# A change to a kernel

A Trainium2 kernel in raw Bass. Each change is traced through the code before it is run; then its result is given, and at the end why.

## The inputs

From the reference program:

~~~python
kernel_name = 'mk_gnn_preln_d2_gnn_r16_832a70'
~~~

The reference program's inputs, by name, type and shape:

~~~text
x: float32 [1250, 512]
src: int32 [21250]
dst: int32 [21250]
L0_gnn_W: float32 [512, 512]
L0_gnn_b_w: float32 [512]
L0_gnn_a: float32 [1024]
L0_gnn_b_a: float32 []
L1_gnn_gate_W: float32 [512, 4]
L1_gnn_gate_b: float32 [4]
L1_gnn_Wl: float32 [4, 2, 512, 512]
L1_gnn_bl: float32 [4, 2, 512]
L1_gnn_Wr: float32 [4, 2, 512, 512]
~~~

## The kernel

This version passes the check below. Parts that the changes do not touch are left out, as marked.

~~~python
from contextlib import ExitStack
import concourse.bass as bass
from concourse import mybir
F32 = mybir.dt.float32
F32R = mybir.dt.float32r
BF16 = mybir.dt.bfloat16
F16 = mybir.dt.float16
I32 = mybir.dt.int32
ALU = mybir.AluOpType
ACT = mybir.ActivationFunctionType
AX = mybir.AxisListType
class Signal:
    def __init__(self, sem, start=0):
        self.sem, self.start = sem, start
    def __call__(self, base, k=0, R=0):
        return self.sem, base + (self.start + k - R)
def gnn_kernel(nc, x, src, dst, W0, b_w, a_vec, b_a, gate_W, gate_b, Wl, bl, Wr, out):
    N, D = x.shape
    E = src.shape[0]
    NE = Wl.shape[0]
    P = 125
    T = N // P
    KC = D // 128
# ... lines 24 to 32 left out
    RA = 5
    Q = 2 * P
# ... lines 35 to 41 stand in the diff
    x_v = x.rearrange("(t p) d -> p t d", p=P)
    out_v = out.rearrange("(t p) d -> p t d", p=P)
    ctx = ExitStack()
    with ctx:
        base = ctx.enter_context(nc.sbuf_tensor("arena", [128, 212800], mybir.dt.uint8))
        origin = 16512
        def at(name, shape, dt, offset):
            return nc.alloc_sbuf_tensor_at(name, shape, dt, offset=origin + offset)
        R1, R2, R3, R4, R5 = 50016, 90976, 130976, 170976, 191456
        o5 = [R5]
        def keep(name, shape, dt):
            size = 1
            for n in shape[1:]:
                size *= n
            size *= 2 if dt in (F16, BF16) else 4
            t = at(name, shape, dt, o5[0])
            o5[0] += (size + 31) // 32 * 32
            return t
        rest = keep("rest", [P, T, 250], F32R)
# ... lines 61 to 67 stand in the diff
        x_stats = keep("x_stats", [P, T, 6], F32)
        x_mv = keep("x_mv", [P, T, 2], F32)
        std = keep("std", [P, T], F32)
        rstd = keep("rstd", [P, T], F32)
# ... lines 72 to 79 left out
        lg = keep("lg", [P, T, NE], F32)
        lg_s = keep("lg_s", [P, T, NE], F32)
        lg_e = keep("lg_e", [P, T, NE], F32)
        lg_m = keep("lg_m", [P, T], F32)
# ... lines 84 to 95 stand in the diff
        nat_lo = at("nat_lo", [P, T, D], F32R, R1 + 20480)
        xs = at("xs", [P, T, D], F32, R4)
        e_i = at("e_i", [HR, 4, P], I32, 0)
# ... lines 99 to 161 left out
        c_nat = at("c_nat", [P, 2, N], F32, R3 + 20000)
        slots = at("slots", [128, 2, 18432], F32R, 0)
        HE, W2 = slots[0:P, 0, 0:T * 1024], slots[:, 0, T * 1024:]
        HE, W2 = (HE.rearrange("p (t d) -> p t d", t=T), W2.rearrange("p (c d) -> p c d", c=2 * KC))
        W1_at = (73728, 187360)
        W1 = [at(f"W1_{k}", [128, KC, 1024], F32R, o) for k, o in enumerate(W1_at)]
        raw = at("raw", [128, KC, D], F32, R4)
        he_t = at("he_t", [P, 4, D], F32, R4 + 8192)
# ... lines 170 to 185 left out
        tile_f = route("tile_f", [P, NT + 1], F32)
# ... lines 187 to 196 left out
        n_e = route("n_e", [P, NE], F32)
        nt_e = route("nt_e", [P, NE], F32)
        end_e = route("end_e", [P, NE], F32)
        base_e = route("base_e", [P, NE], F32)
# ... lines 201 to 231 stand in the diff
            "he_out w2_out")
        t_out = signals("t_out0 t_out1 t_out2 t_out3")
        (marks_ready, route_ready, mask_ready, route_done, fields_ready, default_out, fields_out, rec_in,
# ... lines 235 to 247 stand in the diff
             "rows_ready rows_turned cols_ready spans_ready spans_spread n_ready n_summed tab_f_ready "
             "tab_turned tab_ready offset_p_ready onehot_p_ready")
        column_ready, step_ready, more_ready, batch_done, flag_ready = signals(
# ... lines 251 to 297 left out
        def apart(eng):
            eng.wait_ge(*consts(CONSTS))
        def f32(ap):
            return ap.bitcast(F32)
        def i32(ap):
            return ap.bitcast(I32)
        GROUPS = [range(0, 4), range(4, 7), range(7, T)]
        NGR = len(GROUPS)
# ... lines 306 to 311 stand in the diff
        def bank_of(x, g, t):
            return (x * NGR + g) % 2 * 4 + t - GROUPS[g][0]
        def cut_number(x, k):
            return 4 * x + k
        @block.sync
        def _(sp):
            for s in (c_out, b2_in, he_in, w2_in):
                sp.sem_inc(s.sem, s.start)
            for k, v in enumerate((src, dst)):
                sp.dma_start(e_i[:, 2 * k:2 * k + 2, :],
                             v.rearrange("(h r e) -> r h e", h=2, r=HR)).then_inc(edges_in.sem, 16)
            sp.dma_start(xs[:], x_v).then_inc(x_in.sem, 16)
            sp.dma_start(W0_f[:], W0.rearrange("(c k) d -> k c d", k=128)).then_inc(w0_in.sem, 16)
            sp.dma_start(bw_b[:], b_w.partition_broadcast(P)).then_inc(vec_in.sem, 16)
            sp.dma_start(a_b[:].rearrange("p a d -> p (a d)"), a_vec.partition_broadcast(P)).then_inc(vec_in.sem, 16)
            sp.dma_start(ba_c[:], b_a.partition_broadcast(P)).then_inc(vec_in.sem, 16)
            sp.dma_start(gb_b[:], gate_b.partition_broadcast(P)).then_inc(vec_in.sem, 16)
# ... lines 329 to 332 left out
            sp.dma_start(gw_f[:], gate_W.rearrange("(c k) e -> k c e", k=128)).then_inc(gw_in.sem, 16)
# ... lines 334 to 359 stand in the diff
            for x in range(NE):
# ... lines 361 to 405 stand in the diff
            step = [0]
            def link(ins):
                step[0] += 1
                ins.then_inc(pool_step.sem, 1)
                pool.wait_ge(*pool_step(step[0]))
            for s in (hw_lo_ready, pl_ready, summed, ag_lo_ready):
                pool.sem_inc(s.sem, s.start)
# ... lines 413 to 432 left out
            for k in range(SL):
                c = slice(HR + k * HR // SL, HR + (k + 1) * HR // SL)
                g.tensor_tensor(onehot_p[:, c, :], iota_p[:].unsqueeze(1).broadcast_to([P, HR // SL, P]),
                                e_pg[:, 0, c].unsqueeze(2).broadcast_to([P, HR // SL, P]),
                                ALU.subtract).then_inc(offset_p_ready.sem, 1)
            pool.wait_ge(*w0_hi_ready(1))
            g.tensor_tensor(W0_lo[:], W0_f[:], f32(W0_hi[:]), ALU.subtract).then_inc(w0_lo_ready.sem, 1)
            with pool.Fori(0, T) as t:
                pool.wait_ge(*hw_f_ready(t, 1))
                for k, prod in enumerate((prod_dst, prod_src)):
                    pool.wait_ge(*dots_ready(t * 2, k + 1, 2))
                    g.tensor_tensor(prod[:], hw_f[:], a_b[:, k, :], ALU.mult).then_inc(prod_ready.sem, 1)
                pool.wait_ge(*hw_hi_ready(t, 1))
                g.tensor_tensor(nat_lo[:, bass.ds(t, 1), :].rearrange("p o d -> p (o d)"), hw_f[:],
                                f32(nat_hi[:, bass.ds(t, 1), :].rearrange("p o d -> p (o d)")),
                                ALU.subtract).then_inc(hw_lo_ready.sem, 1)
            with pool.Fori(0, QN) as q:
                for s in range(T):
                    pool.wait_ge(*ph_ready(q * T, s + 1))
                    pool.wait_ge(*p_used(q * T, s + 1, RA))
                    g.tensor_tensor(p_lo[:, s % RA, :], p_f[:, s % RA, :], f32(p_hi[:, s % RA, :]),
                                    ALU.subtract).then_inc(pl_ready.sem, 1)
                    if s == 1:
                        pool.wait_ge(*den_done(q, 1, 1))
                        g.tensor_tensor(p_sum[:], p_f[:, 0, :], p_f[:, 1, :], ALU.add).then_inc(summed.sem, 1)
                    elif s > 1:
                        pool.wait_ge(*summed(q * (T - 1), s - 1))
                        g.tensor_tensor(p_sum[:], p_sum[:], p_f[:, s % RA, :], ALU.add).then_inc(summed.sem, 1)
            for t in range(T):
                pool.wait_ge(*h2_hi_ready(t + 1))
                g.tensor_tensor(nat_lo[:, t, :], h2_f[:, t % RA, :], f32(nat_hi[:, t, :]),
                                ALU.subtract).then_inc(h2_lo_ready.sem, 1)
            def cut_rest(q):
                apart(pool)
                pool.wait_ge(*ag_done(q * KC))
                pool.dma_start(rest_raw[:], ct_d[:, :, bass.ds(q * Q, Q)]).then_inc(rest_in.sem, 16)
                pool.wait_ge(*rest_in(q * 16, 16))
                g.tensor_tensor(rest[:], rest_raw[:], f32(CT_hi[:, :, bass.ds(q * Q, Q)]),
                                ALU.subtract).then_inc(rest_ready.sem, 1)
            beyond = counts_beyond(pool)
# ... lines 473 to 479 stand in the diff
                for c in range(KC):
                    pool.wait_ge(*ag_hi_ready(q * KC, c + 1))
                    g.tensor_tensor(agT_lo[:, c, bass.ds(q * Q, Q)], ag_f[:, c % 2, :],
                                    f32(agT_hi[:, c, bass.ds(q * Q, Q)]), ALU.subtract).then_inc(ag_lo_ready.sem, 1)
            pool.wait_ge(*ag_done(QN * KC))
# ... lines 485 to 488 left out
            g.tensor_copy(tile_f[:], tile_i[:]).then_inc(marks_ready.sem, 1)
# ... lines 490 to 492 left out
            for e in range(NE):
                last = g.memset(first_e[:, e:e + 1], float(e * N))
# ... lines 495 to 501 stand in the diff
            for k in range(2):
                for t in range(T):
                    g.indirect_dma_start(rec_d, bass.IndirectOffsetOnAxis(ap=place_i[k][:, t:t + 1], axis=0),
                                         fields[k][:, t, :], None).then_inc(fields_out.sem, 16)
            pool.wait_ge(*fields_out(16 * 2 * T))
            pool.dma_start(rec[:], rows).then_inc(rec_in.sem, 16)
# ... lines 508 to 511 left out
            def gather_counts(i):
                gather(crow[i % 2][:], c_d, i, 0, crow_in[i % 2])
            def gather_hidden(i):
# ... lines 515 to 529 stand in the diff
                if i + 2 < NT:
                    pool.wait_ge(*crow_turned(3 * (i + 1)))
                    gather_counts(i + 2)
# ... lines 533 to 543 stand in the diff
        def _(act):
            a = nc.scalar
            def copy(o, i):
                return a.activation(o, i, ACT.Copy)
            for s in (window_out, dots_ready, ze_ready, ph_ready):
                act.sem_inc(s.sem, s.start)
            act.wait_ge(*rows_turned(1))
            copy(e_pg[:].rearrange("p a c -> p (a c)"), ps[0:P, 7, 0:2 * NCH]).then_inc(cols_ready.sem, 1)
            act.wait_ge(*w0_in(16))
            copy(W0_hi[:], W0_f[:]).then_inc(w0_hi_ready.sem, 1)
# ... lines 554 to 556 left out
            def norm(t):
                a.activation(h_f[:], xs[:, bass.ds(t, 1), :].rearrange("p o d -> p (o d)"), ACT.Relu,
                             bias=shift[:, bass.ds(t, 1)], scale=rstd[:, bass.ds(t, 1)]).then_inc(h_ready.sem, 1)
            def product_parts(t):
                apart(act)
                act.wait_ge(*hw_f_ready(t, 1))
                copy(nat_hi[:, bass.ds(t, 1), :].rearrange("p o d -> p (o d)"), hw_f[:]).then_inc(hw_hi_ready.sem, 1)
# ... lines 564 to 568 left out
            def tile_and_batch(b, first, last):
                act.wait_ge(*turned(b, 1))
                act.wait_ge(*hw_done(b, 1, 1))
                copy(hT_hi[:], ps[:, 5, 0:KC * P].rearrange("p (c n) -> p c n", n=P)).then_inc(hT_hi_ready.sem, 1)
# ... lines 573 to 587 left out
            for k, n in enumerate(SPREAD):
                act.wait_ge(*sd_spread(k + 1))
                copy(row[0:P, 4 * k * P:(4 * k + n) * P], ps[0:P, SPREAD_BANKS[k], 0:n * P]).then_inc(row_ready.sem, 1)
            with act.Fori(0, QN) as q:
                for s in range(T + 2):
# ... lines 593 to 596 left out
                    if s >= 2:
# ... lines 598 to 601 left out
                        copy(p_hi[:, u % RA, :], p_f[:, u % RA, :]).then_inc(ph_ready.sem, 1)
                    if s >= T + 2 - 6:
                        r = s - (T + 2 - 6)
# ... lines 605 to 611 stand in the diff
            copy(gw_hi[:], gw_f[:]).then_inc(gw_hi_ready.sem, 1)
# ... lines 613 to 615 left out
            for s in range(T + 1):
                if s < T:
# ... lines 618 to 620 left out
                    a.activation(h2_f[:, s % RA, :], xs[:, s, :], ACT.Relu, bias=shift[:, s:s + 1],
                                 scale=rstd[:, s:s + 1]).then_inc(h2_ready.sem, 1)
                if s >= 1:
                    t = s - 1
                    act.wait_ge(*h2_ready(t + 1))
                    copy(nat_hi[:, t, :], h2_f[:, t % RA, :]).then_inc(h2_hi_ready.sem, 1)
                    act.wait_ge(*turned2(t + 1))
                    copy(h2T_hi[:, :, t * P:(t + 1) * P], ps[:, TURN[t % 4], 0:KC * P].rearrange(
# ... lines 629 to 639 stand in the diff
                if k == 0:
# ... lines 641 to 643 left out
                elif x > 0:
                    act.wait_ge(*w2_out(16 * x))
                for c in range(KC):
                    hi = W1[k][:, c, 0:D] if k < 2 else W2[:, (k - 2) * KC + c, 0:D]
                    copy(hi, raw[:, c, :]).then_inc(w_hi_ready.sem, 1)
            def hidden(x, g):
# ... lines 650 to 674 stand in the diff
                if i > 0:
                    act.wait_ge(*acc_ready(i))
# ... lines 677 to 686 stand in the diff
                    turned_high(i)
# ... lines 688 to 694 left out
        def _(dve):
            v = nc.vector
            step = [0]
            def link(ins):
                step[0] += 1
                ins.then_inc(dve_step.sem, 1)
                dve.wait_ge(*dve_step(step[0]))
            for s in (hT_lo_ready, hw_f_ready, pf_ready, x2_ready, inv_row_ready, ag_f_ready):
                dve.sem_inc(s.sem, s.start)
# ... lines 704 to 710 left out
            v.scalar_tensor_tensor(e_g[:], e_dst, float(T), e_t[:], ALU.mult, ALU.add).then_inc(rows_ready.sem, 1)
# ... lines 712 to 731 left out
            v.tensor_scalar(tab_f[:, 1:2], tab_f[:, 1:2], -1.0, None, ALU.add).then_inc(n_ready.sem, 1)
# ... lines 733 to 737 left out
            v.tensor_scalar(flag_i[:, 0:1], fl_f[:, 1:2], EXACT, None, ALU.is_gt).then_inc(flag_ready.sem, 1)
# ... lines 739 to 838 left out
            def weights(q, before):
                for s in range(T + 3):
# ... lines 841 to 843 left out
                    if 1 <= s <= T:
# ... lines 845 to 847 left out
                        v.scalar_tensor_tensor(z_l[:, u % RA, :], z_c[:, u % RA, :], SLOPE, z_c[:, u % RA, :],
                                               ALU.mult, ALU.max).then_inc(zl_ready.sem, 1)
# ... lines 850 to 867 left out
            v.tensor_tensor(gw_lo[:], gw_f[:], f32(gw_hi[:]), ALU.subtract).then_inc(gw_lo_ready.sem, 1)
# ... lines 869 to 871 left out
            for s in range(T + 1):
                if s < T:
                    v.tensor_copy(CT_hi[:, s, :], CT[:, s, :]).then_inc(ct_hi_ready.sem, 1)
                    dve.wait_ge(*h2T_hi_ready(s + 1))
                    v.tensor_tensor(h2T_lo[:, :, s * P:(s + 1) * P], ps[:, TURN[s % 4], 0:KC * P].rearrange(
                        "p (c n) -> p c n", n=P), f32(h2T_hi[:, :, s * P:(s + 1) * P]),
                                    ALU.subtract).then_inc(h2T_lo_ready.sem, 1)
# ... lines 879 to 887 left out
            v.tensor_tensor(lg_s[:], lg[:], over_experts(lg_m[:]), ALU.subtract).then_inc(lg_s_ready.sem, 1)
            with dve.Fori(0, QN) as q:
# ... lines 890 to 894 left out
                v.reciprocal(row[:, bass.ds(q * Q, Q)], row[:, bass.ds(q * Q, Q)]).then_inc(inv_row_ready.sem, 1)
# ... lines 896 to 901 left out
            def cut_low(x, k):
                for c in range(KC):
                    w = W1[k][:, c, :] if k < 2 else W2[:, (k - 2) * KC + c, :]
                    dve.wait_ge(*w_hi_ready(KC * cut_number(x, k) + c + 1))
# ... lines 906 to 912 stand in the diff
                                            accum_out=inv_deg[:, t:t + 1]))
            dve.sem_inc(inv_deg_ready.sem, 1)
            dve.wait_ge(*lg_e_ready(1))
            link(v.tensor_reduce(lg_m[:], lg_e[:], AX.X, ALU.add))
# ... lines 917 to 929 left out
            def hidden(x, g):
                def pre(t):
# ... lines 932 to 938 stand in the diff
                def low(t):
                    n = x * T + t
                    dve.wait_ge(*he_hi_ready(n + 1))
                    v.scalar_tensor_tensor(HE[:, t, D:], he_t[:, n % 4, :], 0.0, f32(HE[:, t, 0:D]), ALU.max,
                                           ALU.subtract).then_inc(he_lo_ready.sem, 1)
# ... lines 944 to 952 left out
            def places():
# ... lines 954 to 958 left out
                link(v.memset(base_e[:, 0:1], 0.0))
                for t in range(1, T):
                    link(v.tensor_tensor(place[:, t, :], place[:, t - 1, :], total[:, t - 1, :], ALU.add))
# ... lines 962 to 972 stand in the diff
                dve.wait_ge(*marks_ready(5))
                link(v.tensor_scalar(tile_e[:], tile_f[0:1, 0:NT], end_e[0:1, 0:1], None, ALU.is_ge))
                for e in range(1, NE - 1):
# ... lines 976 to 986 stand in the diff
                    link(v.tensor_tensor(nth[:, :, e], nth[:, :, e - 1], mask[:, :, e], ALU.add))
                for k in range(2):
                    link(v.scalar_tensor_tensor(picked[:], nth[:], float(k + 1), mask[:], ALU.is_equal, ALU.mult))
                    v.tensor_tensor(prod[0][:], picked[:], place[:], ALU.mult)
# ... lines 991 to 1006 left out
            def counts_in(i):
                if i > 0:
# ... lines 1009 to 1023 stand in the diff
                    cut_low(x, 1)
# ... lines 1025 to 1034 left out
                    cut_low(x + 1, 0)
                hidden(x, 2)
# ... lines 1037 to 1054 stand in the diff
                dve.wait_ge(*tg_ready(i + 1))
# ... lines 1056 to 1062 stand in the diff
                if i == 0:
                    counts_in(1)
# ... lines 1065 to 1073 left out
        def _(pe):
            mm = nc.tensor.matmul
            for s in (step_used, more_used, hw_done, p_used, den_done, ag_done, tiles_done):
                pe.sem_inc(s.sem, s.start)
# ... lines 1078 to 1222 left out
            pe.wait_ge(*ag_f_ready(QN * KC))
            pe.wait_ge(*ag_hi_ready(QN * KC))
            pe.wait_ge(*ag_lo_ready(QN * KC))
            def half(x, g, t, k):
# ... lines 1227 to 1233 left out
                for c in range(KC):
                    if g == 0 and t == 0:
                        pe.wait_ge(*w_lo_ready(KC * cut_number(x, k) + c + 1))
# ... lines 1237 to 1239 left out
            def turn_rows(i):
# ... lines 1241 to 1243 left out
                    with pe.If(beyond):
                        pe.wait_ge(*ctl_ready(3 * i))
# ... lines 1246 to 1253 stand in the diff
                    for t in tiles:
                        last = half(x, g, t, 0)
# ... lines 1256 to 1267 left out
            pe.wait_ge(*table_ready(1))
            def slot_of(i):
# ... lines 1270 to 1277 stand in the diff
            def turn_hidden(i):
                pe.wait_ge(*hrow_in[i % 4](16 * (i // 4 + 1)))
# ... lines 1280 to 1290 stand in the diff
                    pe.wait_ge(*pre_ready((NE - 1) * T + GROUPS[-1][0] + 1))
                    pe.wait_ge(*he_lo_ready((NE - 1) * T + 1))
                else:
                    pe.wait_ge(*agn_ready(i))
# ... lines 1295 to 1311 left out
            def turn_means(i):
                pe.wait_ge(*agn_ready(i + 1))
                if i > 0:
                    pe.wait_ge(*aggT_lo_ready(i))
# ... lines 1316 to 1326 stand in the diff
                elif i == 0:
                    pe.wait_ge(*pre_ready((NE - 1) * T + GROUPS[-1][2] + 1))
                for j, (here, (hi, lo)) in enumerate(((heT_lo_ready, heT), (aggT_lo_ready, aggT))):
# ... lines 1330 to 1334 left out
                last.then_inc(tiles_done.sem, 1)
            for i in range(NT):
                k, he_here, w2_here = slot_of(i)
# ... lines 1338 to 1365 left out
~~~

## The check

Each version is built for the chip and then run in the instruction-level simulator with its race detector on. The run must end, and the outputs must be finite and agree with the reference within bounds. A version can fail by a data race, a semaphore race, a deadlock, NaN or inf, wrong values, a read of memory that it has not written, or a refusal by the build. The simulator fills memory that was never written with NaN and refuses most reads of bytes that still belong to an earlier tile. The race detector takes semaphore waits and drains, with what follows from them, as order. Queue order serves between TensorE's matmuls and transposes, except in the row-tile case below; on another engine it does not order a compute instruction's write after an earlier compute instruction's read, whatever the distance. It also counts as data races, when nothing orders them, two engines on one PSUM bank and 32-partition quadrant, reads included; two matmuls from different row tiles of one tiling mode into one bank and quadrant; and two Pool instructions in which different Q7 cores both read or both write the same 16 partitions, the cores being counted from each operand's start partition. A wait on an engine's compute instruction covers its earlier compute instructions. Most reads of SBUF or PSUM bytes last written under another tensor's name are refused, padding included.

## Change 1, to the kernel above

~~~diff
--- before.py
+++ after.py
@@ -35,7 +35,8 @@
     SLOPE, EPS = 0.2, 1e-5
     EXP_MAX = 88.7
     EXACT = 4096.0
-    NT = (2 * N - NE) // P + NE
+    S = 128
+    NT = (2 * N - NE) // S + NE
     LE = (1, 2, 3, 0)
     assert N == T * P and D == KC * 128 and E == NCH * P and NCH == 2 * HR == NG * G
     assert N == NW * W and NW == T * BW and WT <= 512 and NE == 4
@@ -61,7 +62,7 @@
         rest_raw = at("rest_raw", [P, T, 250], F32, R5)
         prod_src = at("prod_src", [P, D], F32, o5[0])
         ag_f = keep("ag_f", [128, 2, Q], F32)
-        o5[0] = row_at = R5 + 12320
+        o5[0] = row_at = R5 + 12288
         row = keep("row", [128, N], F32)
         ident = keep("ident", [128, 128], F32)
         ones = keep("ones", [P, 128], F32)
@@ -84,12 +85,11 @@
         lg_r = keep("lg_r", [P, T], F32)
         rank = keep("rank", [P, T, NE], F32)
         cmp = keep("cmp", [P, T], F32)
-        tab_t = keep("tab_t", [1, NT, 4], I32)
-        tab_l = keep("tab_l", [1, 2], I32)
+        tab_t = keep("tab_t", [1, NT + 1, 5], I32)
         rec_at = o5[0]
         ones_r = keep("ones_r", [P, 128], F32R)
-        rec = at("rec", [P, NT, 8], F32, rec_at)
-        assert rec_at + NT * 32 <= 212800
+        rec = at("rec", [S, NT, 8], F32, rec_at)
+        assert rec_at + NT * 32 <= 212832
         CT = at("CT", [P, T, N], F32, 0)
         CT_hi = at("CT_hi", [P, T, N], F32R, 0)
         nat_hi = at("nat_hi", [P, T, D], F32R, R1)
@@ -201,31 +201,32 @@
         tile_e = route("tile_e", [1, NT], F32)
         tile_h = route("tile_h", [1, NT], F32)
         assert o6[0] <= 40960
-        crow = [at(f"crow_{k}", [P, N], F32, 147456 + 5024 * k) for k in range(2)]
-        CTs = at("CTs", [P, T, P], F32R, 157504)
-        hrow = [at(f"hrow_{k}", [P, D], F32, 162528 + 2048 * k) for k in range(4)]
-        assert 162528 + 4 * 2048 <= R4
-        b2_b = at("b2_b", [P, NE, D], F32, R4)
-        acc = [at(f"acc_{k}", [P, D], F32, 179168 + 2048 * k) for k in range(2)]
-        agn = at("agn", [P, D], F32, 200384)
-        tm = at("tm", [P, D], F32, 185312)
-        CTl = at("CTl", [P, T, P], F32R, 187360)
-        tg = at("tg", [P, D], F32, 183264)
-        heT_b, aggT_b = (at(n, [128, 2, KC, P], F32R, 192384 + 4000 * k) for k, n in enumerate(("heT", "aggT")))
+        crow = [at(f"crow_{k}", [S, N], F32, 147456 + 5024 * k) for k in range(2)]
+        CTs = at("CTs", [P, T, S], F32R, 157504)
+        hrow = [at(f"hrow_{k}", [S, D], F32, 162624 + 2048 * k) for k in range(4)]
+        assert 162624 + 4 * 2048 <= R4
+        b2_b = at("b2_b", [S, NE, D], F32, R4)
+        acc = [at(f"acc_{k}", [S, D], F32, 179168 + 2048 * k) for k in range(2)]
+        tg = at("tg", [S, D], F32, 183264)
+        tm = at("tm", [S, D], F32, 185312)
+        CTl = at("CTl", [P, T, S], F32R, 187360)
+        heT_b, aggT_b = (at(n, [128, 2, KC, S], F32R, 192480 + 4096 * k) for k, n in enumerate(("heT", "aggT")))
+        agn = at("agn", [S, D], F32, 200672)
+        assert 200672 + 2048 <= row_at
         heT, aggT = ([b[:, k] for k in range(2)] for b in (heT_b, aggT_b))
         ct_d = nc.dram_tensor("ct_d", [P, T, N], F32).ap()
         c_d = nc.dram_tensor("c_d", [N, N], F32).ap()
-        he_d = nc.dram_tensor("he_d", [NE, P, T, 1024], F32).ap()
-        w2_d = nc.dram_tensor("w2_d", [NE, 128, 2 * KC, 1024], F32).ap()
+        he_d = nc.dram_tensor("he_d", [NE, T, P, 1024], F32).ap()
+        w2_d = nc.dram_tensor("w2_d", [NE, 2 * KC, 128, 1024], F32).ap()
         t_d = nc.dram_tensor("t_d", [NE, P, T, D], F32).ap()
-        rec_d = nc.dram_tensor("rec_d", [NT * P, 8], F32).ap()
+        rec_d = nc.dram_tensor("rec_d", [NT * S, 8], F32).ap()
         ps = ctx.enter_context(nc.psum_tensor("ps", [128, 8, 512], F32))
         def signals(names, start=0):
             return [Signal(ctx.enter_context(nc.semaphore(n)), start) for n in names.split()]
         edges_in, x_in, w0_in, vec_in, gw_in, ct_out, x2_out, rest_in = signals(
             "edges_in x_in w0_in vec_in gw_in ct_out x2_out rest_in")
         c_turned, c_nat_ready = signals("c_turned c_nat_ready")
-        (c_out,) = signals("c_out", 32)
+        (c_out,) = signals("c_out", 64)
         (raw_in, b1_in, w_hi_ready, w_lo_ready, inv_deg_ready, wl_done, l1_done, pre_ready, he_hi_ready, he_lo_ready,
          he_out, w2_out) = signals(
             "raw_in b1_in w_hi_ready w_lo_ready inv_deg_ready wl_done l1_done pre_ready he_hi_ready he_lo_ready "
@@ -235,13 +236,14 @@
          table_ready) = signals(
             "marks_ready route_ready mask_ready route_done fields_ready default_out fields_out rec_in table_ready")
         b2_in, he_in, w2_in, tiles_done = signals("b2_in he_in w2_in tiles_done", 1)
+        (out_stored,) = signals("out_stored")
         crow_in = signals("crow_in0 crow_in1")
         hrow_in = signals("hrow_in0 hrow_in1 hrow_in2 hrow_in3")
         acc_in = signals("acc_in0 acc_in1")
         (crow_turned, cts_ready, ctl_ready, hrow_used, heT_hi_ready, heT_lo_ready, agg_done, agn_ready, agg_turned,
-         aggT_hi_ready, aggT_lo_ready, tm_ready, tg_ready, acc_ready, out_stored) = signals(
+         aggT_hi_ready, aggT_lo_ready, tm_ready, tg_ready, acc_ready, settled) = signals(
             "crow_turned cts_ready ctl_ready hrow_used heT_hi_ready heT_lo_ready agg_done agn_ready agg_turned "
-            "aggT_hi_ready aggT_lo_ready tm_ready tg_ready acc_ready out_stored")
+            "aggT_hi_ready aggT_lo_ready tm_ready tg_ready acc_ready settled")
         consts, pool_step, dve_step = signals("consts pool_step dve_step")
         (rows_ready, rows_turned, cols_ready, spans_ready, spans_spread, n_ready, n_summed, tab_f_ready,
          tab_turned, tab_ready, offset_p_ready, onehot_p_ready) = signals(
@@ -306,6 +308,7 @@
         QN = N // Q
         CONSTS = 10
         TURNS = (4, 4, 2)
+        CUTS = (slice(0, 112), slice(112, P))
         TURN = (0, 1, 5, 6)
         SPREAD, SPREAD_BANKS = (4, 4, 2), (7, 5, 6)
         SL = 5
@@ -334,26 +337,25 @@
             with sp.Fori(0, QN) as q:
                 for i in range(2):
                     sp.wait_ge(*c_nat_ready(q * 6, 3 * i + 3))
-                    sp.dma_start(c_d[bass.ds(q * Q + i * P, P), :], c_nat[:, i, :]).then_inc(c_out.sem, 16)
+                    for m in CUTS:
+                        sp.dma_start(c_d[bass.ds(q * Q + i * P + m.start, m.stop - m.start), :], c_nat[m, i, :]
+                                     ).then_inc(c_out.sem, 16)
             sp.wait_ge(*x2_ready(T))
-            sp.dma_start(out_v, xs[:]).then_inc(x2_out.sem, 16)
-            def load_raw(x, k):
-                w = (Wl, Wr)[k % 2][LE[x], k // 2].rearrange("(c k) d -> k c d", k=128)
-                sp.dma_start(raw[:], w).then_inc(raw_in.sem, 16)
+            for m in CUTS:
+                sp.dma_start(out_v[m], xs[m]).then_inc(x2_out.sem, 16)
             def load_b1(x):
                 sp.dma_start(b1_b[:, x % 2, :], bl[LE[x], 0, :].partition_broadcast(P)).then_inc(b1_in.sem, 16)
             def store_group(x, g):
                 for t in GROUPS[g]:
                     sp.wait_ge(*pre_ready(x * T, t + 1))
-                    sp.dma_start(t_d[LE[x], :, t, :], he_t[:, (x * T + t) % 4, :]).then_inc(t_out[(x * T + t) % 4].sem, 16)
+                    n = (x * T + t) % 4
+                    for m in CUTS:
+                        sp.dma_start(t_d[LE[x], m, t, :], he_t[m, n, :]).then_inc(t_out[n].sem, 16)
                     if x < NE - 1:
                         sp.wait_ge(*he_lo_ready(x * T, t + 1))
-                        sp.dma_start(he_d[LE[x], :, t, :], f32(HE[:, t, :])).then_inc(he_out.sem, 16)
-            sp.wait_ge(*x2_out(16))
-            sp.wait_ge(*h2_ready(T))
-            load_raw(0, 0)
-            sp.wait_ge(*w_lo_ready(KC))
-            load_raw(0, 1)
+                        for m in CUTS:
+                            sp.dma_start(he_d[LE[x], t, m, :], f32(HE[m, t, :])).then_inc(he_out.sem, 16)
+            sp.wait_ge(*x2_out(32))
             sp.wait_ge(*inv_deg_ready(1))
             load_b1(0)
             load_b1(1)
@@ -361,45 +363,39 @@
                 if 0 < x < NE - 1:
                     sp.wait_ge(*b1_in(16 * (x + 1)))
                     load_b1(x + 1)
-                sp.wait_ge(*w_lo_ready(KC * (cut_number(x, 1) + 1)))
-                load_raw(x, 2)
                 store_group(x, 0)
-                sp.wait_ge(*w_lo_ready(KC * (cut_number(x, 2) + 1)))
-                load_raw(x, 3)
                 store_group(x, 1)
                 sp.wait_ge(*w_lo_ready(KC * (cut_number(x, 3) + 1)))
                 if x < NE - 1:
-                    load_raw(x + 1, 0)
-                    sp.dma_start(w2_d[LE[x]], f32(W2)).then_inc(w2_out.sem, 16)
-                    sp.wait_ge(*w_lo_ready(KC * (cut_number(x + 1, 0) + 1)))
-                    load_raw(x + 1, 1)
+                    sp.dma_start(w2_d[LE[x]].rearrange("c k d -> k c d"), f32(W2)).then_inc(w2_out.sem, 16)
                 else:
-                    sp.dma_start(b2_b[:],
-                                 bl[:, 1, :].partition_broadcast(P)).then_inc(b2_in.sem, 16)
+                    sp.dma_start(b2_b[:], bl[:, 1, :].partition_broadcast(S)).then_inc(b2_in.sem, 16)
                 store_group(x, 2)
             sp.wait_ge(*l1_done(NE * T))
-            sp.wait_ge(*he_out(16 * (NE - 1) * T))
+            sp.wait_ge(*he_out(32 * (NE - 1) * T))
             sp.wait_ge(*w2_out(16 * (NE - 1)))
             sp.wait_ge(*table_ready(1))
+            HE_IN, W2_IN = 32 * T, 16 * 2 * KC
             def load_expert(e):
                 k = e % 2
-                for n, m in ((0, 112), (112, P)):
-                    sp.dma_start(f32(slots[n:m, k, 0:T * 1024]), he_d[e, n:m].rearrange("p t d -> p (t d)")
-                                 ).then_inc(he_in.sem, 16)
-                sp.dma_start(f32(slots[:, k, T * 1024:]), w2_d[e].rearrange("p c d -> p (c d)")
-                             ).then_inc(w2_in.sem, 16)
+                for t in range(T):
+                    for m in CUTS:
+                        sp.dma_start(f32(slots[m, k, t * 1024:(t + 1) * 1024]), he_d[e, t, m]).then_inc(he_in.sem, 16)
+                for c in range(2 * KC):
+                    sp.dma_start(f32(slots[:, k, (T + c) * 1024:(T + c + 1) * 1024]), w2_d[e, c]
+                                 ).then_inc(w2_in.sem, 16)
             load_expert(1)
             for e in (2, 3):
-                sp.wait_ge(*he_in(32 * (e - 1)))
-                sp.wait_ge(*w2_in(16 * (e - 1)))
+                sp.wait_ge(*he_in(HE_IN * (e - 1)))
+                sp.wait_ge(*w2_in(W2_IN * (e - 1)))
                 if e == 2:
                     sp.wait_ge(*he_lo_ready(NE * T))
-                done = sp.value_load(tab_l[0:1, e - 2:e - 1], min_val=1, max_val=NT + 1)
+                done = sp.value_load(tab_t[0:1, NT:NT + 1, e - 2:e - 1], min_val=1, max_val=NT + 1)
                 sp.wait_ge(tiles_done.sem, done)
                 load_expert(e)
             sp.wait_ge(*out_stored(16 * NT))
-            sp.wait_ge(*he_in(32 * (NE - 1)))
-            sp.wait_ge(*w2_in(16 * (NE - 1)))
+            sp.wait_ge(*he_in(HE_IN * (NE - 1)))
+            sp.wait_ge(*w2_in(W2_IN * (NE - 1)))
         @block.gpsimd
         def _(pool):
             g = nc.gpsimd
@@ -473,7 +469,7 @@
             with pool.If(beyond):
                 pool.wait_ge(*ct_out(16))
                 pool.wait_ge(*ct_hi_ready(T))
-            pool.wait_ge(*c_out(32 * QN))
+            pool.wait_ge(*c_out(64 * QN))
             with pool.Fori(0, QN) as q:
                 with pool.If(beyond):
                     cut_rest(q)
@@ -495,7 +491,7 @@
             last.then_inc(marks_ready.sem, 1)
             link(g.memset(rec[:], 0.0))
             link(g.iota(i32(rec[:, :, 2]), pattern=[[0, NT]], base=N, channel_multiplier=0))
-            rows = rec_d.rearrange("(i p) w -> p i w", p=P)
+            rows = rec_d.rearrange("(i p) w -> p i w", p=S)
             pool.dma_start(rows, rec[:]).then_inc(default_out.sem, 16)
             pool.wait_ge(*default_out(16))
             pool.wait_ge(*fields_ready(1))
@@ -515,15 +511,16 @@
                 gather(hrow[i % 4][:], t_d.rearrange("e p t d -> (e p t) d"), i, 1, hrow_in[i % 4])
             def gather_sum(i):
                 gather(acc[i % 2][:], out, i, 0, acc_in[i % 2])
-            pool.wait_ge(*c_out(32 * QN))
+            pool.wait_ge(*c_out(64 * QN))
             pool.wait_ge(*wl_done(NE * NGR))
             for i in range(2):
                 gather_counts(i)
             for s in t_out:
-                pool.wait_ge(*s(16 * NE * T // 4))
+                pool.wait_ge(*s(32 * NE * T // 4))
             for i in range(4):
                 gather_hidden(i)
-            pool.wait_ge(*x2_out(16))
+            pool.wait_ge(*x2_out(32))
+            pool.wait_ge(*table_ready(1))
             pool.wait_ge(*he_lo_ready(NE * T))
             gather_sum(0)
             for i in range(NT):
@@ -533,11 +530,17 @@
                 if i + 3 < NT and i >= 1:
                     pool.wait_ge(*hrow_used(i))
                     gather_hidden(i + 3)
+                if i + 1 < NT:
+                    earlier = pool.value_load(tab_t[0:1, i + 1:i + 2, 3:4], min_val=16, max_val=16 * NT)
+                if i > 0:
+                    pool.wait_ge(*out_stored(16 * i))
                 pool.wait_ge(*acc_ready(i + 1))
                 g.indirect_dma_start(out, bass.IndirectOffsetOnAxis(ap=i32(rec[:, i, 2:3]), axis=0), acc[i % 2][:], None,
                                      bounds_check=N - 1, oob_is_err=False).then_inc(out_stored.sem, 16)
                 if i + 1 < NT:
-                    pool.wait_ge(*out_stored(16 * (i + 1)))
+                    pool.wait_ge(out_stored.sem, earlier)
+                    pool.sem_inc(settled.sem, 1)
+                    pool.wait_ge(*settled(i + 1))
                     gather_sum(i + 1)
             pool.wait_ge(*out_stored(16 * NT))
         @block.scalar
@@ -605,7 +608,7 @@
                         n = TURNS[r % 3]
                         act.wait_ge(*c_turned(q * 6, r + 1))
                         if r == 0:
-                            act.wait_ge(*c_out(q * 32, 32, 32))
+                            act.wait_ge(*c_out(q * 64, 64, 64))
                         copy(c_nat[:, r // 3, r % 3 * 4 * P:(r % 3 * 4 + n) * P], ps[0:P, 6 + r % 2, 0:n * P]
                              ).then_inc(c_nat_ready.sem, 1)
             act.wait_ge(*gw_in(16))
@@ -629,11 +632,18 @@
                         "p (c n) -> p c n", n=P)).then_inc(h2T_hi_ready.sem, 1)
             act.wait_ge(*lg_s_ready(1))
             a.activation(lg_e[:], lg_s[:], ACT.Exp).then_inc(lg_e_ready.sem, 1)
+            act.wait_ge(*x2_out(32))
+            act.wait_ge(*h2_ready(T))
+            act.dma_start(raw[:], Wl[LE[0], 0].rearrange("(c k) d -> k c d", k=128)).then_inc(raw_in.sem, 16)
             with act.Fori(0, QN) as q:
                 for c in range(KC):
                     apart(act)
                     act.wait_ge(*ag_f_ready(q * KC, c + 1))
                     copy(agT_hi[:, c, bass.ds(q * Q, Q)], ag_f[:, c % 2, :]).then_inc(ag_hi_ready.sem, 1)
+            def load_raw(x, k):
+                w = (Wl, Wr)[k % 2][LE[x], k // 2].rearrange("(c k) d -> k c d", k=128)
+                act.wait_ge(*w_lo_ready(KC * cut_number(x, k)))
+                act.dma_start(raw[:], w).then_inc(raw_in.sem, 16)
             def cut_high(x, k):
                 n = cut_number(x, k)
                 act.wait_ge(*raw_in(16 * (n + 1)))
@@ -650,25 +660,30 @@
                 for t in GROUPS[g]:
                     act.wait_ge(*pre_ready(x * T, t + 1))
                     if x > 0:
-                        act.wait_ge(*he_out(16 * x * T))
+                        act.wait_ge(*he_out(32 * x * T))
                     a.activation(HE[:, t, 0:D], he_t[:, (x * T + t) % 4, :], ACT.Relu).then_inc(he_hi_ready.sem, 1)
             act.wait_ge(*ag_done(QN * KC))
             cut_high(0, 0)
+            load_raw(0, 1)
             act.wait_ge(*ag_lo_ready(QN * KC, 0, 0))
             for x in range(NE):
                 cut_high(x, 1)
+                load_raw(x, 2)
                 hidden(x, 0)
                 cut_high(x, 2)
+                load_raw(x, 3)
                 hidden(x, 1)
                 cut_high(x, 3)
                 if x < NE - 1:
+                    load_raw(x + 1, 0)
                     cut_high(x + 1, 0)
+                    load_raw(x + 1, 1)
                 hidden(x, 2)
             act.wait_ge(*rec_in(16))
             act.wait_ge(*l1_done(NE * T))
             def turned_high(i):
                 act.wait_ge(*hrow_used(i + 1))
-                a.activation(heT[0], ps[:, 3, 0:KC * P].rearrange("p (c n) -> p c n", n=P), ACT.Relu
+                a.activation(heT[0], ps[:, 3, :].rearrange("p (c n) -> p c n", n=S), ACT.Relu
                              ).then_inc(heT_hi_ready.sem, 1)
             def gated(i):
                 act.wait_ge(*tm_ready(i + 1))
@@ -677,10 +692,10 @@
                 a.activation(tg[:], tm[:], ACT.Relu, scale=rec[:, i, 3:4]).then_inc(tg_ready.sem, 1)
             def mean(i):
                 act.wait_ge(*agg_done(i + 1))
-                a.activation(agn[:], ps[0:P, 4, :], ACT.Copy, scale=rec[:, i, 4:5]).then_inc(agn_ready.sem, 1)
+                a.activation(agn[:], ps[:, 4, :], ACT.Copy, scale=rec[:, i, 4:5]).then_inc(agn_ready.sem, 1)
             def mean_high(i):
                 act.wait_ge(*agg_turned(i + 1))
-                copy(aggT[0], ps[:, 5, 0:KC * P].rearrange("p (c n) -> p c n", n=P)
+                copy(aggT[0], ps[:, 5, :].rearrange("p (c n) -> p c n", n=S)
                      ).then_inc(aggT_hi_ready.sem, 1)
             for i in range(NT):
                 if i > 0:
@@ -906,7 +921,7 @@
                     v.tensor_tensor(w[:, D:], raw[:, c, :], f32(w[:, 0:D]), ALU.subtract).then_inc(w_lo_ready.sem, 1)
             cut_low(0, 0)
             cut_low(0, 1)
-            dve.wait_ge(*x2_out(16))
+            dve.wait_ge(*x2_out(32))
             for t in range(T):
                 link(v.tensor_tensor_reduce(out=diag_out[:], in0=row[0:P, t * P:(t + 1) * P], in1=ident[0:P, 0:P],
                                             scale=1.0, scalar=0.0, op0=ALU.mult, op1=ALU.add,
@@ -932,7 +947,7 @@
                     n = x * T + t
                     dve.wait_ge(*l1_done(n + 1))
                     if n >= 4:
-                        dve.wait_ge(*t_out[n % 4](16 * (n // 4)))
+                        dve.wait_ge(*t_out[n % 4](32 * (n // 4)))
                         dve.wait_ge(*he_lo_ready(n - 3))
                     v.tensor_tensor(he_t[:, n % 4, :], ps[0:P, bank_of(x, g, t), :], b1_b[:, x % 2, :], ALU.add
                                     ).then_inc(pre_ready.sem, 1)
@@ -962,11 +977,11 @@
                 link(v.tensor_tensor(n_e[:], place[:, T - 1, :], total[:, T - 1, :], ALU.add))
                 link(v.tensor_scalar(nt_e[:], n_e[:], 0.0, None, ALU.is_gt))
                 for k in range(1, T):
-                    link(v.scalar_tensor_tensor(nt_e[:], n_e[:], float(k * P), nt_e[:], ALU.is_gt, ALU.add))
+                    link(v.scalar_tensor_tensor(nt_e[:], n_e[:], float(k * S), nt_e[:], ALU.is_gt, ALU.add))
                 link(v.tensor_copy(end_e[:, 0:1], nt_e[:, 0:1]))
                 for e in range(1, NE):
                     link(v.tensor_tensor(end_e[:, e:e + 1], end_e[:, e - 1:e], nt_e[:, e:e + 1], ALU.add))
-                link(v.tensor_scalar(base_e[:, 1:NE], end_e[:, 0:NE - 1], float(P), None, ALU.mult))
+                link(v.tensor_scalar(base_e[:, 1:NE], end_e[:, 0:NE - 1], float(S), None, ALU.mult))
                 link(v.tensor_tensor(place[:], place[:], before, ALU.add))
                 link(v.tensor_tensor(place[:], place[:], base_e[:].unsqueeze(1).broadcast_to([P, T, NE]), ALU.add))
             def tables():
@@ -976,11 +991,18 @@
                     link(v.scalar_tensor_tensor(tile_e[:], tile_f[0:1, 0:NT], end_e[0:1, e:e + 1], tile_e[:],
                                                 ALU.is_ge, ALU.add))
                 link(v.tensor_scalar(tile_h[:], tile_e[:], 2.0, -2.0, ALU.is_ge, ALU.mult))
-                v.tensor_tensor(tab_t[:, :, 0], tile_e[:], tile_h[:], ALU.add)
-                v.tensor_scalar(tab_t[:, :, 1], tile_e[:], 32.0, 1.0, ALU.mult, ALU.add)
-                v.tensor_scalar(tab_t[:, :, 2], tile_e[:], 16.0, 1.0, ALU.mult, ALU.add)
-                v.tensor_copy(tab_t[:, :, 3], tile_e[:])
-                v.tensor_scalar(tab_l[:], end_e[0:1, 0:2], 1.0, None, ALU.add).then_inc(table_ready.sem, 1)
+                v.tensor_tensor(tab_t[:, 0:NT, 0], tile_e[:], tile_h[:], ALU.add)
+                v.tensor_scalar(tab_t[:, 0:NT, 1], tile_e[:], 32.0 * T, 1.0, ALU.mult, ALU.add)
+                v.tensor_scalar(tab_t[:, 0:NT, 2], tile_e[:], 32.0 * KC, 1.0, ALU.mult, ALU.add)
+                link(v.tensor_copy(tab_t[:, 0:NT, 4], tile_e[:]))
+                link(v.tensor_scalar(tile_h[:], tile_f[0:1, 0:NT], end_e[0:1, 0:1], end_e[0:1, 0:1], ALU.is_ge,
+                                     ALU.mult))
+                for e in range(1, NE - 1):
+                    link(v.tensor_scalar(tile_e[:], tile_f[0:1, 0:NT], end_e[0:1, e:e + 1], nt_e[0:1, e:e + 1],
+                                         ALU.is_ge, ALU.mult))
+                    link(v.tensor_tensor(tile_h[:], tile_h[:], tile_e[:], ALU.add))
+                v.tensor_scalar(tab_t[:, 0:NT, 3], tile_h[:], 16.0, 16.0, ALU.mult, ALU.max)
+                v.tensor_scalar(tab_t[:, NT, 0:2], end_e[0:1, 0:2], 1.0, None, ALU.add).then_inc(table_ready.sem, 1)
             def records():
                 link(v.tensor_copy(nth[:, :, 0], mask[:, :, 0]))
                 for e in range(1, NE):
@@ -1009,15 +1031,15 @@
                     dve.wait_ge(*agg_done(i))
                 for r, n in enumerate(TURNS):
                     dve.wait_ge(*crow_turned(3 * i + r + 1))
-                    v.tensor_copy(CTs[:, 4 * r:4 * r + n, :], ps[0:P, r, 0:n * P].rearrange("p (c n) -> p c n", n=P)
+                    v.tensor_copy(CTs[:, 4 * r:4 * r + n, :], ps[0:P, r, 0:n * S].rearrange("p (c n) -> p c n", n=S)
                                   ).then_inc(cts_ready.sem, 1)
                 with dve.If(beyond):
                     dve.wait_ge(*cts_ready(3 * (i + 1)))
                     if i == 0:
                         dve.wait_ge(*l1_done(NE * T))
                     for r, n in enumerate(TURNS):
-                        v.tensor_tensor(CTl[:, 4 * r:4 * r + n, :], ps[0:P, r, 0:n * P].rearrange(
-                            "p (c n) -> p c n", n=P), f32(CTs[:, 4 * r:4 * r + n, :]), ALU.subtract
+                        v.tensor_tensor(CTl[:, 4 * r:4 * r + n, :], ps[0:P, r, 0:n * S].rearrange(
+                            "p (c n) -> p c n", n=S), f32(CTs[:, 4 * r:4 * r + n, :]), ALU.subtract
                                         ).then_inc(ctl_ready.sem, 1)
             for x in range(NE):
                 if x > 0:
@@ -1037,18 +1059,18 @@
             dve.wait_ge(*rec_in(16))
             def turned_low(i):
                 dve.wait_ge(*heT_hi_ready(i + 1))
-                v.scalar_tensor_tensor(heT[1], ps[:, 3, 0:KC * P].rearrange("p (c n) -> p c n", n=P), 0.0,
+                v.scalar_tensor_tensor(heT[1], ps[:, 3, :].rearrange("p (c n) -> p c n", n=S), 0.0,
                                        f32(heT[0]), ALU.max, ALU.subtract).then_inc(heT_lo_ready.sem, 1)
             def mean_low(i):
                 dve.wait_ge(*aggT_hi_ready(i + 1))
-                v.tensor_tensor(aggT[1], ps[:, 5, 0:KC * P].rearrange("p (c n) -> p c n", n=P), f32(aggT[0]),
+                v.tensor_tensor(aggT[1], ps[:, 5, :].rearrange("p (c n) -> p c n", n=S), f32(aggT[0]),
                                 ALU.subtract).then_inc(aggT_lo_ready.sem, 1)
             def biased(i):
-                e = dve.value_load(tab_t[0:1, i:i + 1, 3:4], min_val=0, max_val=NE - 1)
+                e = dve.value_load(tab_t[0:1, i:i + 1, 4:5], min_val=0, max_val=NE - 1)
                 dve.wait_ge(*tiles_done(i + 1))
                 if i > 0:
                     dve.wait_ge(*tg_ready(i))
-                v.tensor_tensor(tm[:], ps[0:P, 6 + i % 2, :], b2_b[:, bass.ds(e, 1), :].rearrange("p o d -> p (o d)"),
+                v.tensor_tensor(tm[:], ps[:, 6 + i % 2, :], b2_b[:, bass.ds(e, 1), :].rearrange("p o d -> p (o d)"),
                                 ALU.add).then_inc(tm_ready.sem, 1)
             def summed_up(i):
                 dve.wait_ge(*acc_in[i % 2](16 * (i // 2 + 1)))
@@ -1056,7 +1078,7 @@
                 v.tensor_tensor(acc[i % 2][:], acc[i % 2][:], tg[:], ALU.add).then_inc(acc_ready.sem, 1)
             dve.wait_ge(*b2_in(16))
             for s in t_out:
-                dve.wait_ge(*s(16 * NE * T // 4))
+                dve.wait_ge(*s(32 * NE * T // 4))
             for i in range(NT):
                 if i > 0:
                     biased(i - 1)
@@ -1246,8 +1268,8 @@
                 for r, n in enumerate(TURNS):
                     for k in range(n):
                         t = 4 * r + k
-                        last = nc.tensor.transpose(ps[0:P, r, k * P:(k + 1) * P], crow[i % 2][:, t * P:(t + 1) * P],
-                                                   ident[0:P, 0:P])
+                        last = nc.tensor.transpose(ps[0:P, r, k * S:(k + 1) * S], crow[i % 2][:, t * P:(t + 1) * P],
+                                                   ident[:])
                     last.then_inc(crow_turned.sem, 1)
             for x in range(NE):
                 for g, tiles in enumerate(GROUPS):
@@ -1270,8 +1292,8 @@
                 _, (k,) = nc.values_load_multi_w_load_instructions(
                     tab_t[0:1, i:i + 1, 0:1], engines=[pe.engine], min_val=0, max_val=1,
                     skip_runtime_bounds_check_because="it is 0 or 1")
-                he_here = pe.value_load(tab_t[0:1, i:i + 1, 1:2], min_val=1, max_val=32 * (NE - 1) + 1)
-                w2_here = pe.value_load(tab_t[0:1, i:i + 1, 2:3], min_val=1, max_val=16 * (NE - 1) + 1)
+                he_here = pe.value_load(tab_t[0:1, i:i + 1, 1:2], min_val=1, max_val=32 * T * (NE - 1) + 1)
+                w2_here = pe.value_load(tab_t[0:1, i:i + 1, 2:3], min_val=1, max_val=32 * KC * (NE - 1) + 1)
                 return within(k, 0, 1, skip_runtime_bounds_check_because="it is 0 or 1"), he_here, w2_here
             def part(k, row, first, n):
                 return slots[0:n, bass.ds(k, 1), first:first + D].rearrange("p o d -> p (o d)")
@@ -1280,11 +1302,11 @@
                 if i > 0:
                     pe.wait_ge(*heT_lo_ready(i))
                 for c in range(KC):
-                    last = nc.tensor.transpose(ps[:, 3, c * P:(c + 1) * P], hrow[i % 4][:, c * 128:(c + 1) * 128],
-                                               ident[0:P, 0:P])
+                    last = nc.tensor.transpose(ps[:, 3, c * S:(c + 1) * S], hrow[i % 4][:, c * 128:(c + 1) * 128],
+                                               ident[:])
                 last.then_inc(hrow_used.sem, 1)
             def neighbours(i, k, he_here):
-                o = ps[0:P, 4, :]
+                o = ps[:, 4, :]
                 pe.wait_ge(he_in.sem, he_here)
                 pe.wait_ge(*cts_ready(3 * i + 1))
                 if i == 0:
@@ -1316,11 +1338,11 @@
                 else:
                     pe.wait_ge(*pre_ready((NE - 1) * T + GROUPS[-1][1] + 1))
                 for c in range(KC):
-                    last = nc.tensor.transpose(ps[:, 5, c * P:(c + 1) * P], agn[:, c * 128:(c + 1) * 128],
-                                               ident[0:P, 0:P])
+                    last = nc.tensor.transpose(ps[:, 5, c * S:(c + 1) * S], agn[:, c * 128:(c + 1) * 128],
+                                               ident[:])
                 last.then_inc(agg_turned.sem, 1)
             def transformed(i, k, w2_here):
-                o = ps[0:P, 6 + i % 2, :]
+                o = ps[:, 6 + i % 2, :]
                 pe.wait_ge(w2_in.sem, w2_here)
                 if i > 1:
                     pe.wait_ge(*tm_ready(i - 1))
~~~

### Trace

1. Hunks in order.
   - Constants: S=128 added; NT divides by S.
   - SBUF: `row_at` drops 32 bytes, `tab_t` becomes [1,24,5], `tab_l` goes, `rec` has 128 rows, the limit is 212832.
   - Tile buffers get S rows or columns; `he_d` and `w2_d` are reordered.
   - Signals: `c_out` starts at 64, `out_stored` moves, `settled` is new; `CUTS` is added.
   - sync: stores split in two, weight loads removed, `load_expert` split by t and c.
   - gpsimd: waits rescaled, `table_ready` wait, register wait, `settled`.
   - scalar: weight loads issued here; full-bank reads.
   - vector: S in counts, new column 3, full-bank reads.
   - tensor: `ident[:]`, 128-wide outputs.

2. Sizes. `TURNS` gives T=10, so N=1250; D=512, KC=4, NE=4. Old NT = 2496//125+4 = 23; new NT = 2496//128+4 = 23. `nt_e` compares against k*128 up to 1152, so n=1250 gives 10 = ceil(1250/128).

3. Does the tail fit? Old `tab_t` is 368, padded to 384, plus `tab_l` 32, so 416. The new one is 24*20 = 480. Net with `row_at` is +64-32 = +32, and the limit rises by 32. The end address is at most 16512+212832 = 229344, under 229376 (224 KiB). `W1_1` spans 187360 to 187360+16384 = 203744, and `row` now starts at 191456+12288 = 203744: adjacent, no overlap. `prod_src` ends at R5+10016+2048 = R5+12064. Users of `row_at` in left-out lines cannot be seen.

4. Do the tile buffers abut correctly?
   - `crow` 147456 to 157504, `CTs` +5120 = 162624, `hrow` +8192 = 170816, under 170976.
   - `b2_b` 170976 to 179168, `acc` to 183264, `tg` to 185312, `tm` to 187360.
   - `CTl` +5120 = 192480, `heT` +4096 = 196576, `aggT` to 200672, `agn` to 202720, under 203744.
   
   None overlaps another. Old data below them: the hidden gathers follow `wl_done(NE * NGR)`, `acc` follows `t_out` and `he_lo_ready(NE * T)`, and `CTl` waits `l1_done(NE * T)`.

5. `c_out`: each q adds 2*2*16 = 64. The scalar wait `c_out(q * 64, 64, 64)` is q*64+64. At q=0 the initial 64 meets it; at q=1, 128 needs all four stores of q=0. The final wait 320+64 = 384 equals the total. `x2_out` is two increments of 16, and all printed waits ask 32.

6. `t_out`: slot n%4 receives 32 per use; `pre` waits 32*(n//4). The final value is 10*32 = 320 = 32*40//4. `he_out` adds 32 per tile, and x=1 waits 320, all of x=0. Stores of x=1 need `he_lo_ready`, behind that wait, so no other increment can meet it.

7. `load_expert`: per expert 20 transfers give 320, and 8 give 128. Column 1 is 320e+1, column 2 is 128e+1, matching the start value 1. For e=2, sync waits 321 and 129 before loading, so PE's 321 can only come from expert 1. The slices [112,1024], [13,1024] and [128,1024] match `he_d[e, t, m]` and `w2_d[e, c]`; `slots` offset (T+c)*1024 matches the view of W2.

8. Weight loads on the scalar queue. Removed from sync: `x2_out`, `h2_ready(T)` and the `w_lo_ready` waits. The scalar engine repeats the first two before load 0. `load_raw(x, k)` waits `w_lo_ready(KC * cut_number(x, k))`, every low cut of the previous number. Each low cut waits for its `w_hi_ready`, so both readers of `raw` have finished. For (0,1) the value is 4; for (1,0) it is 16.

9. Can these new waits deadlock? Scalar at `load_raw(x, 2)` needs the vector engine's `cut_low(x, 1)`, which for x>0 opens the vector loop after `hidden(x-1, 2)`; scalar did its own `hidden(x-1, 2)` before. `load_raw(x+1, 1)` needs `cut_low(x+1, 0)`, which precedes `hidden(x, 2)` on the vector engine. `load_raw(x, 3)` needs `cut_low(x, 2)`, whose vector predecessor `hidden(x, 0)` needs scalar work already issued. The order inside lines 1025 to 1034 is partly unseen. Sync's `w_lo_ready` for cut 3 no longer depends on sync's loads. No cycle appears. `b2_b` over `raw` starts after the last low cut.

10. PE and PSUM. Transposes of `crow` [128,125] go to `ps[0:P, r, k*128...]`; four fill 512 columns, one bank. `hrow` and `agn` give 4*128 = 512. By the Trainium skill's PSUM page a matmul output must fit one 2 KiB bank, and these do. 125 partitions already touched all four quadrants, so conflicts do not widen. `ident[:]` is declared [128,128]; its initialisation is left out. The matmuls write all 512 columns read by `ps[:, 3, :]` and `ps[:, 5, :]`.

11. `rec` rows 125 to 127: the memset covers them, iota sets column 2 to N, and the reload takes all 128 rows. So `gather` on padding reads row 0, and its scatter is dropped by `bounds_check=N - 1`.

12. `tables()`. Column 0 reads `tile_h`, then the linked column-4 copy finishes before `tile_h` is overwritten; each `tile_e` rewrite follows a link. Two pointer scalars share F32, as the Trainium skill's Vector page asks. `tile_h` for tile i sums the tiles of finished experts, i.e. the first tile index of its expert. `table_ready` sits on the last write and covers earlier ones; gpsimd waits for it before its `value_load`. Row NT writes only 0:2, and only those are read.

13. Is the relaxed store wait sound? At iteration i, `out_stored(16 * i)` leaves one scatter in flight, so no increment is ambiguous, and `acc[(i+1)%2]` is free because scatter i-1 is done. For the first tile of an expert `earlier` is 16*(i+1), the full wait. At i=0 the minimum 16 waits for scatter 0. Mid-expert, gather i+1 overlaps scatter i, whose rows are different nodes of one expert. `settled` counts one per trip, i+1 matches.

14. Would the detector treat both as whole-`out` accesses? The 20 scatters into `rec_d` run together with only one closing wait in passing code, so overlapping indirect transfers on distinct rows are tolerated there. That shows write against write; read against write is an inference.

15. Padding reads row 0. Node 0 takes an expert's first place, so its scatter is in tile s; padding is in the expert's last tile. They overlap only if that expert has exactly two tiles (129 to 255 nodes) or is the last expert with one tile followed by an unused tile. The mean count is 625, about five tiles, so this needs a skewed gate and node 0 in that expert. Possible, not indicated. Values would survive, since padding is dropped.

16. Weighing: all counts, bytes and shapes close. The riskiest access is `gather_sum(i + 1)` beside scatter i, ordered by `pool.wait_ge(out_stored.sem, earlier)` for every row of an earlier expert; a data race on row 0 is the main residue. The forecast is a pass.

Verdict before the run: it passes the check (chance of passing: 75 in 100).

### Result

The version passed the check. It also gave the right result on a Trainium2 chip.

## Why change 1 passed

A near version failed with a data race:

~~~text
RaceCondition: Single-core race (core 0)
WRITE(tile_h_178) without proper synchronization with prior op READ(tile_h_178) which is DVE instruction #832, but this WRITE is only synchronized with DVE instructions through #831.
Prior Instruction I-4428 : DVE TensorTensor wait:S[dve_step]>=91 out=[dt.int32@tab_t_75_set:[[120, 1], [5, 23]]] in=[dt.float32@tile_e_177_set:[[23, 1], [1, 23]], dt.float32@tile_h_178_set:[[23, 1], [1, 23]]] op=AluOpType.add 
[cut]
~~~

From that version to this one (the hunks that bear on the fault; 6 others are left out):

~~~diff
--- before.py
+++ after.py
@@ -997,5 +995,5 @@
                 v.tensor_scalar(tab_t[:, 0:NT, 1], tile_e[:], 32.0 * T, 1.0, ALU.mult, ALU.add)
                 v.tensor_scalar(tab_t[:, 0:NT, 2], tile_e[:], 32.0 * KC, 1.0, ALU.mult, ALU.add)
-                v.tensor_copy(tab_t[:, 0:NT, 4], tile_e[:])
+                link(v.tensor_copy(tab_t[:, 0:NT, 4], tile_e[:]))
                 link(v.tensor_scalar(tile_h[:], tile_f[0:1, 0:NT], end_e[0:1, 0:1], end_e[0:1, 0:1], ALU.is_ge,
                                      ALU.mult))
~~~

The easiest place to break is the reuse of `tile_h` in `tables()`. `v.tensor_tensor(tab_t[:, 0:NT, 0], tile_e[:], tile_h[:], ALU.add)` reads it, and four instructions later `link(v.tensor_scalar(tile_h[:], ...))` overwrites it on the same engine. The deciding rule is the checker's: on an engine other than TensorE, queue order does not order a compute instruction's write after an earlier compute instruction's read, whatever the distance.

In this version the instruction just before the overwrite is `link(v.tensor_copy(tab_t[:, 0:NT, 4], tile_e[:]))`. `link` increments `dve_step` and waits for it, and a wait on an engine's compute instruction covers its earlier compute instructions, so the read has ended. The same wait covers the readers of `tile_e`, which the loop rewrites.

The near version had the copy without `link`. Its message names the TensorTensor on `tab_t`, `tile_e` and `tile_h` as the prior read, #832, and says the write was ordered only through #831. The writer is cut from the print; it is likely that first overwrite. The link on the copy is the differing line that closes this race.

The 6 other hunks are not printed, and what they prevent was not run in isolation.

The trace in hindsight. The forecast was right. Step 12 decided it: "the linked column-4 copy finishes before `tile_h` is overwritten" is the line whose absence failed the near version. Step 16 nevertheless ranked the `out` gather beside the scatter as the riskiest access, and that is not what the near run tripped on. Step 8 errs in one detail: sync keeps an `x2_out` wait, now `sp.wait_ge(*x2_out(32))`, and the `w_lo_ready` wait for cut 3, so these were not all removed; its conclusion about `raw` stands. 

The pass settles, for the inputs run, step 9's deadlock question and step 14's inference about a gather beside a scatter. The row 0 overlap of step 15 needs a skewed gate and stays not run. Step 3 on users of `row_at`, step 9 on the vector loop, step 10 on `ident` and step 11 on `gather` rest partly on left-out lines.

